# A change to a kernel

A Trainium2 kernel in raw Bass. Each change is traced through the code before it is run; then its result is given, and at the end why.

## The inputs

From the reference program:

~~~python
kernel_name = 'mk_vit_tower_postln_d1_tok_img768_r4_305197'
~~~

The reference program's inputs, by name, type and shape:

~~~text
x: float32 [32, 3, 96, 96]
L0_tok_W_proj: float32 [768, 192]
L0_tok_ln1_g: float32 [768]
L0_tok_ln1_b: float32 [768]
L0_tok_ln2_g: float32 [192]
L0_tok_ln2_b: float32 [192]
L0_attn_W_qkv: float32 [192, 576]
L0_attn_W_proj: float32 [192, 192]
L0_attn_b_proj: float32 [192]
L0_attn_temp: float32 [8, 1, 1]
L0_ffn_slot_params: float32 [192, 8, 4]
L0_ffn_scale: float32 []
L0_ffn_W_down: float32 [8, 192, 24]
L0_ffn_b_down: float32 [8, 24]
L0_ffn_W_up: float32 [8, 24, 192]
L0_ffn_b_up: float32 [8, 192]
~~~

## The kernel

This version passes the check below. Parts that the changes do not touch are left out, as marked.

~~~python
from contextlib import ExitStack
import numpy as np
import concourse.bass as bass
from concourse import mybir
F32 = mybir.dt.float32
ACT = mybir.ActivationFunctionType
ALU = mybir.AluOpType
AX = mybir.AxisListType
B, CH, IMG, PATCH = 32, 3, 96, 16
SIDE = IMG // PATCH
TOK = SIDE * SIDE
NTOK = B * TOK
D = 192
HEADS, DH = 8, D // 8
PD = CH * PATCH * PATCH
KC = PD // 128
GI = 3
NG = (B + GI - 1) // GI
F = D // 2
NE, NP = 8, 4
SL = NE * NP
HID = D // 8
HB = ((0, 4), (4, 8), (8, NG))
NEG = -1.0e30
EPS_TOK, EPS_LN, EPS_L2 = 1e-6, 1e-5, 1e-6
def images(g):
    return min(GI, B - g * GI)
def tokens(g):
    return images(g) * TOK
def build(nc, x, x_t, w_tok, ln1_g, ln1_b, ln2_g, ln2_b, g2col, b2col, w_qkv, w_proj, b_proj, temp, slots, scale,
          w_down, b_down, w_up, b_up, ident_h, imgsel_h, negmask_h, pads_h, out):
    ctx = ExitStack()
    with ctx:
        def sb(name, shape):
            return ctx.enter_context(nc.sbuf_tensor(name, shape, F32))
        def sem(name):
            return ctx.enter_context(nc.semaphore(name))
        ident = sb("ident", [128, 128])
        imgsel = sb("imgsel", [128, GI])
# ... lines 40 to 50 left out
        g2row = sb("g2row", [128, D])
# ... lines 52 to 60 left out
        spn = sb("spn", [F, 2, NP])
        spe = sb("spe", [F, 2, NP])
# ... lines 63 to 69 left out
        phalf = sb("phalf", [128, 8])
        NB = 4
        xs = sb("xs", [128, NB, PD])
# ... lines 73 to 76 left out
        y1 = sb("y1", [128, NB, D])
        xT = sb("xT", [128, KC * NTOK])
        st2 = sb("st2", [128, 2, 6])
# ... lines 80 to 103 stand in the diff
        yT = sb("yT", [F, NY, 2, GI, TOK])
        st3 = sb("st3", [128, 2, 6])
# ... lines 106 to 110 left out
        xn = sb("xn", [128, NG, D])
# ... lines 112 to 123 left out
        cT = sb("cT", [GI * SL, NG, GI * TOK])
        xt = sb("xt", [F, 2, B, NE, NP])
        hb = sb("hb", [128, 2, B, NE, NP])
        NQ = 3
        yt = sb("yt", [GI * SL, NQ, D])
        z2 = sb("z2", [128, NQ, D])
        st4 = sb("st4", [128, 2, 6])
        mv4 = sb("mv4", [128, NG, 2])
        var4 = sb("var4", [128, NG])
        rstd4 = sb("rstd4", [128, NG])
# ... lines 134 to 176 stand in the diff
        ln1_in = sem("ln1_in")
        wtok_in = sem("wtok_in")
# ... lines 179 to 182 left out
        attn_in = sem("attn_in")
        slots_in = sem("slots_in")
        experts_in = sem("experts_in")
        out_done = [sem(f"out_done{i}") for i in range(NQ)]
        cleared = sem("cleared")
        wqk_ready = sem("wqk_ready")
        wv_ready = sem("wv_ready")
        rowsum_ready = sem("rowsum_ready")
        sp_sq = sem("sp_sq")
        sp_sum = sem("sp_sum")
        sp_root = sem("sp_root")
# ... lines 194 to 196 left out
        sp_ready = sem("sp_ready")
# ... lines 198 to 207 left out
        y1_ready = sem("y1_ready")
# ... lines 209 to 212 left out
        rstd2_ready = sem("rstd2_ready")
        n_ready = sem("n_ready")
        htp_ready = sem("htp_ready")
        hT_ready = sem("hT_ready")
        rmul_ready = sem("rmul_ready")
# ... lines 218 to 220 left out
        qk_ready = sem("qk_ready")
        nrmp_ready = sem("nrmp_ready")
        nsq_ready = sem("nsq_ready")
# ... lines 224 to 235 stand in the diff
        yp_ready = sem("yp_ready")
        rden_ready = sem("rden_ready")
        y_ready = sem("y_ready")
        prp_ready = sem("prp_ready")
        z_ready = sem("z_ready")
# ... lines 241 to 248 left out
        xnT_ready = sem("xnT_ready")
        lgp_ready = sem("lgp_ready")
        lm_ready = sem("lm_ready")
# ... lines 252 to 255 left out
        eD_ready = sem("eD_ready")
        rD_ready = sem("rD_ready")
        eD_scaled = sem("eD_scaled")
        dcp_ready = sem("dcp_ready")
        dm_ready = sem("dm_ready")
        cT_ready = sem("cT_ready")
        xtlp_ready = sem("xtlp_ready")
        xt_ready = sem("xt_ready")
        hp_ready = sem("hp_ready")
        hb_ready = sem("hb_ready")
# ... lines 266 to 323 left out
        def _(pe):
            def offset():
                pe.wait_ge(ln1_in, 32)
                pe.wait_ge(wtok_in, 16)
                for kc in range(KC):
                    mm = pe.matmul(bwp(), b1[:, kc:kc + 1].broadcast_to([128, 128]), wt[:, kc, :],
                                   start=kc == 0, stop=kc == KC - 1)
                mm.then_inc(bwp_ready, 1)
            def column_means():
                pe.wait_ge(share_set, 1)
                for kc in range(KC):
                    pe.wait_ge(wg_ready, kc + 1)
                    mm = pe.matmul(csp(), share[:, :], wg[:, kc, :], start=kc == 0, stop=kc == KC - 1)
                mm.then_inc(csp_ready, 1)
            def token(g):
# ... lines 339 to 363 stand in the diff
                                   start=f == 0, stop=f == 1)
                mm.then_inc(qkp_ready, 1)
            def norms(g):
                pe.wait_ge(sq_ready, g + 1)
                if g >= 1:
                    pe.wait_ge(nsq_ready, g)
                for j in range(2):
                    for m in range(2):
                        mm = pe.matmul(nrmp(g)[:, 2 * j + m, :],
                                       sq[0:tokens(g), g % 2, j, 4 * m:4 * m + 4, :].rearrange("p h d -> p (h d)"),
                                       imgsel[0:tokens(g), 0:images(g)], start=True, stop=True)
                mm.then_inc(nrmp_ready, 1)
# ... lines 376 to 387 stand in the diff
                if g >= 1:
                    pe.wait_ge(v_ready, g)
                for m in range(2):
                    for f in range(2):
                        mm = pe.matmul(vp(g)[:, m, :], wv[:, f, 4 * m:4 * m + 4, :].rearrange("p h d -> p (h d)"),
                                       hT[:, f, t0:t0 + tokens(g)], start=f == 0, stop=f == 1)
                mm.then_inc(vp_ready, 1)
            def mix(g):
# ... lines 396 to 402 stand in the diff
                                       vT[:, m, g * GI + i, :], start=True, stop=True)
# ... lines 404 to 419 stand in the diff
                mm.then_inc(xntp_ready, 1)
# ... lines 421 to 427 stand in the diff
                                   start=f == 0, stop=f == 1)
# ... lines 429 to 451 stand in the diff
                mm.then_inc(xtlp_ready, 1)
            def hidden(b):
                i0, i1 = HB[b][0] * GI, min(B, HB[b][1] * GI)
                pe.wait_ge(xt_ready, HB[b][1])
                if b >= 2:
                    pe.wait_ge(hb_ready, b - 1)
                for n in range(NE):
                    j = n % 4
                    for f in range(2):
                        mm = pe.matmul(hp(b, i1 - i0)[32 * j:32 * j + HID, n // 4, :, :], wd[:, f, n, :],
                                       xt[:, f, i0:i1, n, :], start=f == 0, stop=f == 1,
                                       tile_position=(0, 32 * j))
                mm.then_inc(hp_ready, 1)
            def slot_out(g):
                i0, ni = g * GI, images(g)
                pe.wait_ge(hb_ready, 1 + sum(g >= e for _, e in HB[:-1]))
                if g >= 2:
                    pe.wait_ge(yt_ready, g - 1)
                for e in range(2):
                    mm = pe.matmul(ytp(g), hb[:, e, i0:i0 + ni, :, :].rearrange("p i n q -> p (i n q)"),
                                   wu[:, e, :], start=e == 0, stop=e == 1)
                mm.then_inc(ytp_ready, 1)
# ... lines 474 to 479 stand in the diff
                          start=True, stop=True).then_inc(yop_ready, 1)
# ... lines 481 to 487 stand in the diff
                if g >= 2:
                    turn_h(g - 2)
# ... lines 490 to 549 stand in the diff
                dve.wait_ge(ln1_in, 32)
                dve.wait_ge(wtok_in, 16)
                for kc in range(KC):
                    dve.tensor_scalar(wg[:, kc, :], wt[:, kc, :], g1[:, kc:kc + 1], None,
                                      ALU.mult).then_inc(wg_ready, 1)
                dve.wait_ge(wg_ready, KC)
                dve.wait_ge(csp_ready, 1)
                dve.tensor_tensor(wc[:, :, :], wg[:, :, :], csp().unsqueeze(1).broadcast_to([128, KC, D]),
# ... lines 558 to 561 left out
            def x_stats(g):
# ... lines 563 to 566 left out
                for h in range(2):
                    ins = dve.bn_stats(st1[0:n, g % 2, h, :], xs[0:n, g % NB, h * (PD // 2):(h + 1) * (PD // 2)])
# ... lines 569 to 571 left out
            def ln2_stats(g):
# ... lines 573 to 577 left out
                dve.scalar_tensor_tensor(y1[0:n, g % NB, :], tokp(g), rstd1[0:n, g:g + 1], bw[0:n, :],
                                         ALU.mult, ALU.add).then_inc(y1_ready, 1)
                dve.wait_ge(y1_ready, g + 1)
                if g >= 2:
                    dve.wait_ge(mv2_ready, g - 1)
                dve.bn_stats(st2[0:n, g % 2, :], y1[0:n, g % NB, :]).then_inc(st2_ready, 1)
                dve.wait_ge(st2_ready, g + 1)
                dve.bn_aggr(mv2[0:n, g, :], st2[0:n, g % 2, :]).then_inc(mv2_ready, 1)
# ... lines 586 to 595 stand in the diff
                for f in range(2):
                    dve.tensor_copy(wqk[:, f, :, :, :],
                                    wraw[:, f, :, :, 0:2].rearrange("p h d j -> p j h d")).then_inc(wqk_ready, 1)
# ... lines 599 to 611 stand in the diff
                dve.reciprocal(spe[:, :, :], spn[:, :, :]).then_inc(sp_inv, 1)
                dve.wait_ge(sp_inv, 1)
                for f in range(2):
                    ins = dve.tensor_tensor(spsq[:, f, :, :], spraw[:, f, :, :],
                                            spe[:, f, :].unsqueeze(1).broadcast_to([F, NE, NP]), ALU.mult)
                ins.then_inc(sp_scaled, 1)
                dve.wait_ge(sp_scaled, 1)
                for i in range(GI):
                    ins = dve.tensor_scalar(sp3[:, :, i, :, :].rearrange("p f n q -> p f (n q)"),
                                            spsq[:, :, :, :].rearrange("p f n q -> p f (n q)"),
                                            scl[:, 0:1], None, ALU.mult)
                ins.then_inc(sp_ready, 1)
            def norm_sums(g):
# ... lines 625 to 670 stand in the diff
                if g >= NY:
                    dve.wait_ge(prp_ready, g - NY + 1)
                dve.reciprocal(rden[:, g % NY, :, 0:ni], yp(g)[:, :, 0:ni, TOK]).then_inc(rden_ready, 1)
                dve.wait_ge(rden_ready, g + 1)
                dve.tensor_tensor(yT[:, g % NY, :, 0:ni, :], yp(g)[:, :, 0:ni, 0:TOK],
                                  rden[:, g % NY, :, 0:ni].unsqueeze(3).broadcast_to([F, 2, ni, TOK]),
                                  ALU.mult).then_inc(y_ready, 1)
            def residual(g):
                n = tokens(g)
                dve.wait_ge(prp_ready, g + 1)
                dve.wait_ge(r_ready, g + 1)
                dve.tensor_tensor(z[0:n, g, :], prp(g), z[0:n, g, :], ALU.add).then_inc(z_ready, 1)
                dve.wait_ge(z_ready, g + 1)
                dve.bn_stats(st3[0:n, g % 2, :], z[0:n, g, :]).then_inc(st3_ready, 1)
                dve.wait_ge(st3_ready, g + 1)
                dve.bn_aggr(mv3[0:n, g, :], st3[0:n, g % 2, :]).then_inc(mv3_ready, 1)
            def h1(g):
# ... lines 688 to 708 left out
            def max_d(g):
                s = images(g) * SL
                dve.wait_ge(ltp_ready, g + 1)
                if g >= NX:
                    dve.wait_ge(eD_ready, g - NX + 1)
                dve.tensor_reduce(mD[0:s, g % NX:g % NX + 1], ltp(g), AX.X, ALU.max,
                                  negate=True).then_inc(mD_ready, 1)
            def scale_d(g):
                n, s = tokens(g), images(g) * SL
                dve.wait_ge(eD_ready, g + 1)
                dve.wait_ge(eC_ready, g + 1)
                dve.reciprocal(rC[0:n, g:g + 1], sC[0:n, g:g + 1])
                dve.reciprocal(rD[0:s, g:g + 1], sD[0:s, g:g + 1]).then_inc(rD_ready, 1)
                dve.wait_ge(rD_ready, g + 1)
                dve.tensor_scalar(eD[0:s, g % NX, 0:n], eD[0:s, g % NX, 0:n], rD[0:s, g:g + 1], None,
                                  ALU.mult).then_inc(eD_scaled, 1)
            def take_d(g):
                n, s = tokens(g), images(g) * SL
                dve.wait_ge(dcp_ready, g + 1)
# ... lines 728 to 739 stand in the diff
                if g >= NQ:
                    dve.wait_ge(yop_ready, g - NQ + 1)
                dve.tensor_tensor(yt[0:s, g % NQ, :], ytp(g), bu[0:s, :], ALU.add).then_inc(yt_ready, 1)
            def last_residual(g):
                n = tokens(g)
                dve.wait_ge(yop_ready, g + 1)
                dve.scalar_tensor_tensor(z2[0:n, g % NQ, :], yop(g), rC[0:n, g:g + 1], z[0:n, g, :],
                                         ALU.mult, ALU.add).then_inc(z2_ready, 1)
                dve.wait_ge(z2_ready, g + 1)
                dve.bn_stats(st4[0:n, g % 2, :], z2[0:n, g % NQ, :]).then_inc(st4_ready, 1)
                dve.wait_ge(st4_ready, g + 1)
                dve.bn_aggr(mv4[0:n, g, :], st4[0:n, g % 2, :]).then_inc(mv4_ready, 1)
            def last_norm(g):
                n = tokens(g)
                dve.wait_ge(rstd4_ready, g + 1)
                if g >= NQ:
                    dve.wait_ge(out_done[g % NQ], 16 * (g // NQ))
                dve.tensor_scalar(o4[0:n, g % NQ, :], z2[0:n, g % NQ, :], mv4[0:n, g, 0:1],
                                  rstd4[0:n, g:g + 1], ALU.subtract, ALU.mult).then_inc(o4_ready, 1)
            token_weights()
            x_stats(0)
            for s in range(NG + 1):
                if s + 1 < NG:
                    x_stats(s + 1)
                if s < NG:
# ... lines 765 to 805 stand in the diff
                t0 = g * GI * TOK
                act.wait_ge(htp_ready, g + 1)
                for f in range(2):
                    ins = act.activation(hT[:, f, t0:t0 + tokens(g)], htp(g)[:, f, :], ACT.Identity,
                                         bias=b2[:, f:f + 1], scale=g2[:, f:f + 1])
                ins.then_inc(hT_ready, 1)
            def take_qk(g):
                n, ni = tokens(g), images(g)
# ... lines 814 to 816 left out
                if g >= NK:
                    act.wait_ge(gramp_ready, g - NK + 1)
# ... lines 819 to 829 stand in the diff
                act.activation(vT[:, :, i0:i0 + ni, 0:TOK], vp(g).rearrange("p m (i n) -> p m i n", i=ni),
                               ACT.Copy).then_inc(v_ready, 1)
            def exp_e(g):
# ... lines 833 to 841 stand in the diff
                    act.wait_ge(lgp_ready, g - NX + 1)
                act.activation(xnT[:, g % NX, :, 0:tokens(g)], xntp(g), ACT.Copy).then_inc(xnT_ready, 1)
            def exp_c(g):
                n, s = tokens(g), images(g) * SL
                act.wait_ge(mC_ready, g + 1)
                if g >= NX:
                    act.wait_ge(dcp_ready, g - NX + 1)
                act.activation(eC[0:n, g % NX, 0:s], lm[0:n, g % NX, 0:s], ACT.Exp,
                               bias=mC[0:n, g % NX:g % NX + 1], accum_out=sC[0:n, g:g + 1]).then_inc(eC_ready, 1)
            def exp_d(g):
                n, s = tokens(g), images(g) * SL
# ... lines 853 to 858 stand in the diff
                for n in range(NE):
                    r = slice(32 * (n % 4), 32 * (n % 4) + HID)
                    ins = act.activation(hb[r, n // 4, i0:i1, n, :], hp(b, i1 - i0)[r, n // 4, :, :],
# ... lines 862 to 890 stand in the diff
            pool.memset(mhalf[:, :], -0.5).then_inc(cleared, 1)
            pool.memset(phalf[:, :], 0.5)
# ... lines 893 to 900 stand in the diff
            pool.memset(hb[:, :, :, :, :], 0.0).then_inc(cleared, 1)
            pool.wait_ge(cleared, 8)
# ... lines 903 to 910 left out
            def ln2_root(g):
                n = tokens(g)
                pool.wait_ge(mv2_ready, g + 1)
                pool.tensor_scalar(var2[0:n, g:g + 1], mv2[0:n, g, 1:2], EPS_TOK, None,
                                   ALU.add).then_inc(var2_ready, 1)
                pool.wait_ge(var2_ready, g + 1)
                pool.tensor_tensor(rstd2[0:n, g:g + 1], var2[0:n, g:g + 1], mhalf[0:n, 0:1],
                                   ALU.pow).then_inc(rstd2_ready, 1)
# ... lines 919 to 925 stand in the diff
                ni = images(g)
                pool.wait_ge(nsq_ready, g + 1)
                pool.tensor_tensor(rn[:, g, :, 0:ni], nsq[:, g, :, 0:ni],
                                   mhalf[:, :].rearrange("p (j i) -> p j i", j=4)[:, :, 0:ni],
                                   ALU.pow).then_inc(rn_ready, 1)
                pool.wait_ge(rn_ready, g + 1)
                pool.tensor_tensor(rqt[:, g, :, 0:ni], rn[:, g, 0:2, 0:ni],
                                   tempc[:, :].unsqueeze(2).broadcast_to([128, 2, ni]),
                                   ALU.mult).then_inc(rqt_ready, 1)
            def ln3_root(g):
# ... lines 936 to 944 left out
            def ln4_root(g):
# ... lines 946 to 950 left out
                pool.tensor_tensor(rstd4[0:n, g:g + 1], var4[0:n, g:g + 1], mhalf[0:n, 0:1],
                                   ALU.pow).then_inc(rstd4_ready, 1)
            ln1_root(0)
            for g in range(NG):
# ... lines 955 to 976 stand in the diff
    token = np.arange(128) // TOK
    imgsel = (token[:, None] == np.arange(GI)[None, :]).astype(np.float32)
    slot = np.arange(GI * SL) // SL
    negmask = np.where(token[:, None] == slot[None, :], 0.0, NEG).astype(np.float32)
    unused = (np.arange(128) % 32 >= DH).astype(np.float32)
    pads = np.stack([unused, unused * np.float32(NEG)], axis=1).astype(np.float32)
    return {"ident": np.eye(128, dtype=np.float32), "imgsel": imgsel, "negmask": negmask, "pads": pads}
# ... lines 984 to 1021 left out
~~~

## The check

Each version is built for the chip and then run in the instruction-level simulator with its race detector on. The run must end, and the outputs must be finite and agree with the reference within bounds. A version can fail by a data race, a semaphore race, a deadlock, NaN or inf, wrong values, a read of memory that it has not written, or a refusal by the build. The simulator fills memory that was never written with NaN and refuses most reads of bytes that still belong to an earlier tile.

## Change 1, to the kernel above

~~~diff
--- before.py
+++ after.py
@@ -80,24 +80,23 @@
         mv2 = sb("mv2", [128, NG, 2])
         var2 = sb("var2", [128, NG])
         rstd2 = sb("rstd2", [128, NG])
-        NN = 4
-        n2 = sb("n2", [128, NN, D])
         z = sb("z", [128, NG, D])
         hT = sb("hT", [F, 2, NTOK])
         NK = 3
-        kp = sb("kp", [128, NK, HEADS, 32])
-        qm = sb("qm", [128, NK, GI, D])
+        qp = sb("qp", [128, NK, HEADS, 32])
+        km = sb("km", [128, NK, GI, D])
         sq = sb("sq", [128, 2, 2, HEADS, 32])
         nsq = sb("nsq", [128, NG, 4, GI])
         rn = sb("rn", [128, NG, 4, GI])
         rqt = sb("rqt", [128, NG, 2, GI])
         NS = 4
-        e1 = sb("e1", [128, NS, 2, GI, 32])
-        e2 = sb("e2", [128, NS, 2, GI, 32])
+        rkb = sb("rkb", [128, 2, 2, GI, 32])
+        sc = sb("sc", [128, 2, 2, GI, DH])
+        e2 = sb("e2", [128, NS, 2, GI, DH])
         mx = sb("mx", [128, NS, 2, GI])
         pr = sb("pr", [128, NS, 2, GI, 32])
-        PTW = 3 * DH + 32
-        pt = sb("pt", [128, NS, 2 * GI, PTW])
+        pc = sb("pc", [128, 2, 2 * GI, 32])
+        pt = sb("pt", [128, NS, 2 * GI, F])
         vT = sb("vT", [128, 2, B, TOK + 1])
         NY = 3
         rden = sb("rden", [F, NY, 2, GI])
@@ -134,43 +133,43 @@
         o4 = sb("o4", [128, NQ, D])
         ps = ctx.enter_context(nc.psum_tensor("ps", [128, 8, 512], F32))
         def csp():
-            return ps[:, 4, 0:D]
+            return ps[:, 0, 0:D]
         def bwp():
-            return ps[:, 5, 0:D]
+            return ps[:, 1, 0:D]
         def tokp(g):
-            return ps[0:tokens(g), g % 4, 0:D]
+            return ps[0:tokens(g), 6 + g % 2, 0:D]
         def htp(g):
-            return ps[0:F, 6 + g % 2, 0:2 * GI * TOK].rearrange("p (f n) -> p f n", f=2)[:, :, 0:tokens(g)]
+            return ps[0:F, 5, 0:2 * GI * TOK].rearrange("p (f n) -> p f n", f=2)[:, :, 0:tokens(g)]
         def qkp(g):
-            return ps[0:tokens(g), g % 2, 0:2 * D]
+            return ps[0:tokens(g), 0, 0:2 * D]
+        def vp(g):
+            return ps[:, 1, 0:2 * GI * TOK].rearrange("p (m n) -> p m n", m=2)[:, :, 0:tokens(g)]
         def nrmp(g):
             return ps[:, 2, 0:4 * GI].rearrange("p (j i) -> p j i", j=4)[:, :, 0:images(g)]
         def gramp(g):
-            return ps[:, 3:5, 0:GI * F].rearrange("p b (i c) -> p b i c", i=GI)
-        def vp(g):
-            return ps[:, 5, 0:2 * GI * TOK].rearrange("p (m n) -> p m n", m=2)[:, :, 0:tokens(g)]
+            return ps[:, 3, 0:2 * GI * DH].rearrange("p (m i e) -> p m i e", m=2, i=GI)[:, :, 0:images(g), :]
         def yp(g):
-            return ps[0:F, 6, 0:2 * GI * (TOK + 1)].rearrange("p (m i n) -> p m i n", m=2, i=GI)
+            return ps[0:F, 4, 0:2 * GI * (TOK + 1)].rearrange("p (m i n) -> p m i n", m=2, i=GI)
         def prp(g):
-            return ps[0:tokens(g), 7, 0:D]
+            return ps[0:tokens(g), 4, 0:D]
         def xntp(g):
-            return ps[0:F, g % 2, 0:2 * GI * TOK].rearrange("p (f n) -> p f n", f=2)[:, :, 0:tokens(g)]
+            return ps[0:F, 5, 0:2 * GI * TOK].rearrange("p (f n) -> p f n", f=2)[:, :, 0:tokens(g)]
         def lgp(g):
-            return ps[0:tokens(g), 2, 0:images(g) * SL]
+            return ps[0:tokens(g), 6, 0:images(g) * SL]
         def ltp(g):
-            return ps[0:images(g) * SL, 3, 0:tokens(g)]
+            return ps[0:images(g) * SL, 6, 0:tokens(g)]
         def dp(g):
-            return ps[0:tokens(g), 4 + g % 2, 0:images(g) * SL]
+            return ps[0:tokens(g), 7, 0:images(g) * SL]
         def cp(g):
-            return ps[0:images(g) * SL, 4 + g % 2, 128:128 + tokens(g)]
+            return ps[0:images(g) * SL, 7, 128:128 + tokens(g)]
         def xtlp(g):
-            return ps[0:F, 6 + g % 2, 0:2 * GI * SL].rearrange("p (f s) -> p f s", f=2)[:, :, 0:images(g) * SL]
+            return ps[0:F, 7, 0:2 * GI * SL].rearrange("p (f s) -> p f s", f=2)[:, :, 0:images(g) * SL]
         def hp(b, ni):
             return ps[:, b % 2, 0:2 * ni * NP].rearrange("p (e i s) -> p e i s", e=2, i=ni)
         def ytp(g):
             return ps[0:images(g) * SL, 2 + g % 2, 0:D]
         def yop(g):
-            return ps[0:tokens(g), 4 + g % 2, 0:D]
+            return ps[0:tokens(g), (4, 1)[g % 2], 0:D]
         x_in = [sem(f"x_in{g}") for g in range(NG)]
         xT_in = [sem(f"xT_in{g}") for g in range(NG)]
         ident_in = sem("ident_in")
@@ -224,12 +223,13 @@
         rn_ready = sem("rn_ready")
         rqt_ready = sem("rqt_ready")
         gramp_ready = sem("gramp_ready")
-        e1_ready = sem("e1_ready")
-        e1_turned = sem("e1_turned")
+        rkb_ready = sem("rkb_ready")
+        sc_ready = sem("sc_ready")
         e2_scaled = sem("e2_scaled")
         mx_ready = sem("mx_ready")
         e2_ready = sem("e2_ready")
         pr_ready = sem("pr_ready")
+        pc_ready = sem("pc_ready")
         pt_ready = sem("pt_ready")
         vp_ready = sem("vp_ready")
         v_ready = sem("v_ready")
@@ -339,25 +339,25 @@
                 n = tokens(g)
                 o = g * GI * TOK * KC
                 pe.wait_ge(xT_in[g], 16)
-                if g >= 4:
-                    pe.wait_ge(y1_ready, g - 3)
+                if g >= 2:
+                    pe.wait_ge(y1_ready, g - 1)
                 for kc in range(KC):
                     mm = pe.matmul(tokp(g), xT[:, o + kc * n:o + (kc + 1) * n], wc[:, kc, :],
                                    start=kc == 0, stop=kc == KC - 1)
                 mm.then_inc(tokp_ready, 1)
             def turn_h(g):
                 pe.wait_ge(n_ready, g + 1)
-                if g >= 2:
-                    pe.wait_ge(hT_ready, g - 1)
+                if g >= 1:
+                    pe.wait_ge(hT_ready, g)
                 for f in range(2):
-                    mm = pe.transpose(htp(g)[:, f, :], n2[0:tokens(g), g % NN, f * F:(f + 1) * F],
+                    mm = pe.transpose(htp(g)[:, f, :], z[0:tokens(g), g, f * F:(f + 1) * F],
                                       ident[0:tokens(g), 0:tokens(g)])
                 mm.then_inc(htp_ready, 1)
             def qk(g):
                 t0 = g * GI * TOK
                 pe.wait_ge(hT_ready, g + 1)
-                if g >= 2:
-                    pe.wait_ge(qk_ready, g - 1)
+                if g >= 1:
+                    pe.wait_ge(qk_ready, g)
                 for f in range(2):
                     mm = pe.matmul(qkp(g), hT[:, f, t0:t0 + tokens(g)],
                                    wqk[:, f, :, :, :].rearrange("p j h d -> p (j h d)"),
@@ -376,12 +376,13 @@
             def gram(g):
                 pe.wait_ge(qk_ready, g + 1)
                 if g >= 1:
-                    pe.wait_ge(e1_ready, g)
+                    pe.wait_ge(e2_scaled, g)
                 for m in range(2):
-                    mm = pe.matmul(gramp(g)[:, m, 0:images(g), :],
-                                   kp[0:tokens(g), g % NK, 4 * m:4 * m + 4, :].rearrange("p h d -> p (h d)"),
-                                   qm[0:tokens(g), g % NK, 0:images(g), m * F:(m + 1) * F],
-                                   start=True, stop=True)
+                    for j in range(4):
+                        h = 4 * m + j
+                        mm = pe.matmul(gramp(g)[32 * j:32 * j + 32, m, :, :], qp[0:tokens(g), g % NK, h, :],
+                                       km[0:tokens(g), g % NK, 0:images(g), DH * h:DH * h + DH],
+                                       start=True, stop=True, tile_position=(0, 32 * j))
                 mm.then_inc(gramp_ready, 1)
             def values(g):
                 t0 = g * GI * TOK
@@ -396,7 +397,7 @@
                 pe.wait_ge(pt_ready, g + 1)
                 pe.wait_ge(v_ready, g + 1)
                 if g >= 1:
-                    pe.wait_ge(y_ready, g)
+                    pe.wait_ge(z_ready, g)
                 for m in range(2):
                     for i in range(images(g)):
                         mm = pe.matmul(yp(g)[:, m, i, :], pt[:, g % NS, GI * m + i, 0:F],
@@ -404,16 +405,14 @@
                 mm.then_inc(yp_ready, 1)
             def project(g):
                 pe.wait_ge(y_ready, g + 1)
-                if g >= 1:
-                    pe.wait_ge(z_ready, g)
                 for m in range(2):
                     mm = pe.matmul(prp(g), yT[:, g % NY, m, 0:images(g), :].rearrange("p i n -> p (i n)"),
                                    wp[:, m, :], start=m == 0, stop=m == 1)
                 mm.then_inc(prp_ready, 1)
             def turn_xn(g):
                 pe.wait_ge(xn_ready, g + 1)
-                if g >= 2:
-                    pe.wait_ge(xnT_ready, g - 1)
+                if g >= 1:
+                    pe.wait_ge(xnT_ready, g)
                 for f in range(2):
                     mm = pe.transpose(xntp(g)[:, f, :], xn[0:tokens(g), g, f * F:(f + 1) * F],
                                       ident[0:tokens(g), 0:tokens(g)])
@@ -421,7 +420,7 @@
             def logits(g):
                 pe.wait_ge(xnT_ready, g + 1)
                 if g >= 1:
-                    pe.wait_ge(lm_ready, g)
+                    pe.wait_ge(eD_ready, g)
                 for f in range(2):
                     mm = pe.matmul(lgp(g), xnT[:, g % NX, f, 0:tokens(g)],
                                    sp3[:, f, 0:images(g), :, :].rearrange("p i n q -> p (i n q)"),
@@ -429,23 +428,19 @@
                 mm.then_inc(lgp_ready, 1)
             def turn_l(g):
                 pe.wait_ge(lm_ready, g + 1)
-                if g >= 1:
-                    pe.wait_ge(eD_ready, g)
                 pe.transpose(ltp(g), lm[0:tokens(g), g % NX, 0:images(g) * SL],
                              ident[0:tokens(g), 0:tokens(g)]).then_inc(ltp_ready, 1)
             def turn_dc(g):
                 n, s = tokens(g), images(g) * SL
                 pe.wait_ge(eD_scaled, g + 1)
                 pe.wait_ge(eC_ready, g + 1)
-                if g >= 2:
-                    pe.wait_ge(dm_ready, g - 1)
-                    pe.wait_ge(cT_ready, g - 1)
+                if g >= 1:
+                    pe.wait_ge(xt_ready, g)
                 pe.transpose(dp(g), eD[0:s, g % NX, 0:n], ident[0:s, 0:s])
                 pe.transpose(cp(g), eC[0:n, g % NX, 0:s], ident[0:n, 0:n]).then_inc(dcp_ready, 1)
             def slot_in(g):
                 pe.wait_ge(dm_ready, g + 1)
-                if g >= 2:
-                    pe.wait_ge(xt_ready, g - 1)
+                pe.wait_ge(cT_ready, g + 1)
                 for f in range(2):
                     mm = pe.matmul(xtlp(g)[:, f, :], xn[0:tokens(g), g, f * F:(f + 1) * F],
                                    dm[0:tokens(g), g % NX, 0:images(g) * SL], start=True, stop=True)
@@ -474,6 +469,10 @@
             def combine(g):
                 pe.wait_ge(yt_ready, g + 1)
                 pe.wait_ge(cT_ready, g + 1)
+                if g == 0:
+                    pe.wait_ge(z_ready, NG)
+                if g == 1:
+                    pe.wait_ge(hb_ready, 2)
                 if g >= 2:
                     pe.wait_ge(z2_ready, g - 1)
                 pe.matmul(yop(g), cT[0:images(g) * SL, g, 0:tokens(g)], yt[0:images(g) * SL, g % NQ, :],
@@ -481,7 +480,7 @@
             offset()
             column_means()
             pe.wait_ge(wc_ready, 1)
-            for g in range(NG):
+            for g in range(NG - 2):
                 token(g)
                 if g == 2:
                     pe.wait_ge(ident_in, 16)
@@ -490,60 +489,76 @@
             pe.wait_ge(wqk_ready, 2)
             pe.wait_ge(wv_ready, 2)
             pe.wait_ge(masks_in, 48)
-            pe.wait_ge(y1_ready, NG)
             pe.wait_ge(bw_ready, 1)
-            for s in range(NG + 5):
+            for s in range(NG + 3):
                 if s < NG:
                     qk(s)
-                if s < 2:
-                    turn_h(NG - 2 + s)
+                if s == 0:
+                    token(NG - 2)
+                    turn_h(NG - 4)
+                if s == 3:
+                    pe.wait_ge(sp_ready, 1)
+                    pe.wait_ge(y1_ready, NG)
+                if s >= 3:
+                    logits(s - 3)
+                if s < NG:
+                    norms(s)
+                if s == NG:
+                    pe.wait_ge(experts_in, 16 * (3 + 4))
+                    pe.wait_ge(qk_ready, NG)
+                    hidden(0)
+                if s > NG:
+                    slot_out(4 * (s - NG - 1))
+                    slot_out(4 * (s - NG - 1) + 1)
+                if s >= 3:
+                    turn_l(s - 3)
+                if s < NG:
+                    values(s)
+                if s == NG:
+                    pe.wait_ge(v_ready, NG)
+                    hidden(1)
+                if s == 0:
+                    token(NG - 1)
+                    turn_h(NG - 3)
+                if s == 1:
+                    turn_h(NG - 2)
+                    turn_h(NG - 1)
+                    pe.wait_ge(attn_in, 32)
+                if s > NG:
+                    combine(4 * (s - NG - 1))
+                    slot_out(4 * (s - NG - 1) + 2)
                 if 1 <= s <= NG:
-                    norms(s - 1)
+                    mix(s - 1)
+                if s >= 3:
+                    turn_dc(s - 3)
+                if s > NG:
+                    combine(4 * (s - NG - 1) + 1)
+                    slot_out(4 * (s - NG - 1) + 3)
+                if s < NG:
+                    gram(s)
+                if s >= 3:
+                    slot_in(s - 3)
+                if s > NG:
+                    combine(4 * (s - NG - 1) + 2)
+                if 1 <= s <= NG:
+                    project(s - 1)
                 if s == 2:
                     pe.wait_ge(hT_ready, NG)
                 if 2 <= s < NG + 2:
-                    values(s - 2)
-                    gram(s - 2)
-                if 4 <= s < NG + 4:
-                    mix(s - 4)
-                if s == 5:
-                    pe.wait_ge(attn_in, 32)
-                if s >= 5:
-                    project(s - 5)
-            pe.wait_ge(sp_ready, 1)
-            pe.wait_ge(qk_ready, NG)
-            pe.wait_ge(nsq_ready, NG)
-            pe.wait_ge(e1_ready, NG)
-            pe.wait_ge(v_ready, NG)
-            pe.wait_ge(y_ready, NG)
-            for s in range(NG + 4):
-                if s < NG:
-                    turn_xn(s)
-                if 1 <= s <= NG:
-                    logits(s - 1)
-                if 2 <= s <= NG + 1:
-                    turn_l(s - 2)
-                if 3 <= s <= NG + 2:
-                    turn_dc(s - 3)
-                if s == 4:
-                    pe.wait_ge(z_ready, NG)
-                if s >= 4:
-                    slot_in(s - 4)
-            pe.wait_ge(experts_in, 16 * (3 + 4))
-            pe.wait_ge(xnT_ready, NG)
-            hidden(0)
-            hidden(1)
-            pe.wait_ge(lm_ready, NG)
-            pe.wait_ge(eD_ready, NG)
-            pe.wait_ge(dm_ready, NG)
-            pe.wait_ge(cT_ready, NG)
-            for s in range(NG + 1):
-                if s == 1:
-                    hidden(2)
-                if s < NG:
-                    slot_out(s)
-                if s >= 1:
-                    combine(s - 1)
+                    turn_xn(s - 2)
+                if s == NG:
+                    pe.wait_ge(nsq_ready, NG)
+                    pe.wait_ge(e2_scaled, NG)
+                if s == NG + 1:
+                    combine(3)
+            hidden(2)
+            slot_out(8)
+            combine(7)
+            slot_out(9)
+            combine(8)
+            slot_out(10)
+            combine(9)
+            combine(10)
         @block.vector
         def _(dve):
             def token_weights():
@@ -586,10 +601,7 @@
             def ln2_norm(g):
                 n = tokens(g)
                 dve.wait_ge(rstd2_ready, g + 1)
-                if g >= NN:
-                    dve.wait_ge(htp_ready, g - NN + 1)
-                    dve.wait_ge(rmul_ready, g - NN + 1)
-                dve.tensor_scalar(n2[0:n, g % NN, :], y1[0:n, g % NB, :], mv2[0:n, g, 0:1],
+                dve.tensor_scalar(z[0:n, g, :], y1[0:n, g % NB, :], mv2[0:n, g, 0:1],
                                   rstd2[0:n, g:g + 1], ALU.subtract, ALU.mult).then_inc(n_ready, 1)
             def weights():
                 dve.wait_ge(wqkv_in, 16)
@@ -599,13 +611,14 @@
                 dve.wait_ge(cleared, 8)
                 for f in range(2):
                     dve.tensor_copy(wv[:, f, :, 0:DH], wraw[:, f, :, :, 2]).then_inc(wv_ready, 1)
-            def slot_weights():
+            def slot_sums():
                 dve.wait_ge(slots_in, 32)
                 dve.tensor_tensor(spsq[:, :, :, :], spraw[:, :, :, :], spraw[:, :, :, :],
                                   ALU.mult).then_inc(sp_sq, 1)
                 dve.wait_ge(sp_sq, 1)
                 dve.tensor_reduce(spn[:, :, :], spsq[:, :, :, :].rearrange("p f n q -> p f q n"),
                                   AX.X, ALU.add).then_inc(sp_sum, 1)
+            def slot_scale():
                 dve.wait_ge(sp_root, 1)
                 dve.tensor_scalar(spn[:, :, :], spe[:, :, :], EPS_L2, None, ALU.add).then_inc(sp_eps, 1)
                 dve.wait_ge(sp_eps, 1)
@@ -625,46 +638,38 @@
                 dve.wait_ge(nrmp_ready, g + 1)
                 dve.tensor_scalar(nsq[:, g, :, 0:images(g)], nrmp(g), pads[:, 0:1], None,
                                   ALU.add).then_inc(nsq_ready, 1)
-            def heads(g):
+            def scales(g):
                 ni = images(g)
-                dve.wait_ge(gramp_ready, g + 1)
                 dve.wait_ge(rn_ready, g + 1)
-                if g >= NS:
-                    dve.wait_ge(e1_turned, g - NS + 1)
-                for j in range(4):
-                    r = slice(32 * j, 32 * j + 32)
-                    ins = dve.tensor_tensor(
-                        e1[r, g % NS, :, 0:ni, 0:DH], gramp(g)[r, :, 0:ni, DH * j:DH * j + DH],
-                        rn[r, g, 2:4, 0:ni].unsqueeze(3).broadcast_to([32, 2, ni, DH]), ALU.mult)
-                ins.then_inc(e1_ready, 1)
-            def rows_e(g):
+                if g >= 2:
+                    dve.wait_ge(e2_scaled, g - 1)
+                dve.transpose(rkb[:, g % 2, :, 0:ni, :],
+                              rn[:, g, 2:4, 0:ni].unsqueeze(3).broadcast_to([128, 2, ni, 32])).then_inc(rkb_ready, 1)
+                dve.wait_ge(rkb_ready, g + 1)
+                dve.wait_ge(rqt_ready, g + 1)
+                dve.tensor_tensor(sc[:, g % 2, :, 0:ni, :], rkb[:, g % 2, :, 0:ni, 0:DH],
+                                  rqt[:, g, :, 0:ni].unsqueeze(3).broadcast_to([128, 2, ni, DH]),
+                                  ALU.mult).then_inc(sc_ready, 1)
+            def scores(g):
                 ni = images(g)
                 s = g % NS
-                v = e2[:, s, :, 0:ni, 0:DH]
-                dve.wait_ge(e1_ready, g + 1)
+                v = e2[:, s, :, 0:ni, :]
+                dve.wait_ge(gramp_ready, g + 1)
+                dve.wait_ge(sc_ready, g + 1)
                 if g >= NS:
                     dve.wait_ge(pr_ready, g - NS + 1)
-                dve.transpose(e2[:, s, :, :, :].rearrange("p m i e -> p (m i e)"),
-                              e1[:, s, :, :, :].rearrange("p m i e -> p (m i e)")).then_inc(e1_turned, 1)
-                dve.wait_ge(e1_turned, g + 1)
-                dve.wait_ge(rqt_ready, g + 1)
-                dve.tensor_tensor(v, v, rqt[:, g, :, 0:ni].unsqueeze(3).broadcast_to([128, 2, ni, DH]),
-                                  ALU.mult).then_inc(e2_scaled, 1)
+                dve.tensor_tensor(v, gramp(g), sc[:, g % 2, :, 0:ni, :], ALU.mult).then_inc(e2_scaled, 1)
                 dve.wait_ge(e2_scaled, g + 1)
                 dve.tensor_reduce(mx[:, s, :, 0:ni], v, AX.X, ALU.max).then_inc(mx_ready, 1)
                 dve.wait_ge(mx_ready, g + 1)
                 dve.tensor_tensor(v, v, mx[:, s, :, 0:ni].unsqueeze(3).broadcast_to([128, 2, ni, DH]),
                                   ALU.subtract).then_inc(e2_ready, 1)
-            def blocks(g):
-                s = g % NS
+            def turn_p(g):
                 dve.wait_ge(pr_ready, g + 1)
-                if g >= NS:
-                    dve.wait_ge(yp_ready, g - NS + 1)
-                for j in range(4):
-                    r = slice(32 * j, 32 * j + 32)
-                    ins = dve.transpose(pt[r, s, :, DH * j:DH * j + 32],
-                                        pr[r, s, :, :, :].rearrange("p m i e -> p (m i) e"))
-                ins.then_inc(pt_ready, 1)
+                if g >= 2:
+                    dve.wait_ge(pt_ready, g - 1)
+                dve.transpose(pc[:, g % 2, :, :].rearrange("p b d -> p (b d)"),
+                              pr[:, g % NS, :, :, :].rearrange("p m i e -> p (m i e)")).then_inc(pc_ready, 1)
             def y_norm(g):
                 ni = images(g)
                 dve.wait_ge(yp_ready, g + 1)
@@ -728,12 +733,6 @@
                 if g >= NX:
                     dve.wait_ge(xtlp_ready, g - NX + 1)
                 dve.tensor_copy(dm[0:n, g % NX, 0:s], dp(g)).then_inc(dm_ready, 1)
-                dve.tensor_copy(cT[0:s, g, 0:n], cp(g)).then_inc(cT_ready, 1)
-            def take_slots(g):
-                i0, ni = g * GI, images(g)
-                dve.wait_ge(xtlp_ready, g + 1)
-                dve.tensor_copy(xt[:, :, i0:i0 + ni, :, :].rearrange("p f i n q -> p f (i n q)"),
-                                xtlp(g)).then_inc(xt_ready, 1)
             def slot_bias(g):
                 s = images(g) * SL
                 dve.wait_ge(ytp_ready, g + 1)
@@ -765,41 +764,68 @@
                     ln2_stats(s)
                 if s == 2:
                     weights()
-                if s >= 1:
+                if 1 <= s < NG - 1:
                     ln2_norm(s - 1)
-            slot_weights()
-            for s in range(1, NG + 7):
+                if s == NG - 2:
+                    slot_sums()
+                if s == NG - 1:
+                    ln2_norm(NG - 3)
+                    norm_sums(0)
+                if s >= NG - 1:
+                    ln2_norm(s - 1)
+            scales(0)
+            for s in range(1, NG + 3):
                 if s <= NG:
-                    norm_sums(s - 1)
+                    scores(s - 1)
+                if s >= 3:
+                    mask_logits(s - 3)
+                if s <= NG:
+                    turn_p(s - 1)
+                if s < NG:
+                    norm_sums(s)
+                if s == 2:
+                    slot_scale()
+                if s >= 3:
+                    max_d(s - 3)
                 if 2 <= s < NG + 2:
-                    heads(s - 2)
-                    rows_e(s - 2)
-                if 3 <= s < NG + 3:
-                    blocks(s - 3)
-                if 4 <= s < NG + 4:
-                    y_norm(s - 4)
-                if 5 <= s < NG + 5:
-                    residual(s - 5)
-                if s >= 6 and s - 6 < NG:
-                    h1(s - 6)
-            for s in range(NG + 5):
+                    h1(s - 2)
+                if s >= 3:
+                    scale_d(s - 3)
+                if s > NG:
+                    slot_bias(4 * (s - NG - 1))
+                    slot_bias(4 * (s - NG - 1) + 1)
+                if s <= NG:
+                    y_norm(s - 1)
+                if s > NG:
+                    last_residual(4 * (s - NG - 1))
+                    slot_bias(4 * (s - NG - 1) + 2)
+                if s >= 3:
+                    take_d(s - 3)
                 if s < NG:
-                    mask_logits(s)
-                if 1 <= s <= NG:
-                    max_d(s - 1)
-                if 2 <= s <= NG + 1:
-                    scale_d(s - 2)
-                if 3 <= s <= NG + 2:
-                    take_d(s - 3)
-                if 4 <= s <= NG + 3:
-                    take_slots(s - 4)
-            for s in range(NG + 2):
-                if s < NG:
-                    slot_bias(s)
-                if 1 <= s <= NG:
-                    last_residual(s - 1)
-                if s >= 2:
-                    last_norm(s - 2)
+                    scales(s)
+                if s > NG:
+                    last_norm(4 * (s - NG - 1))
+                    last_residual(4 * (s - NG - 1) + 1)
+                    slot_bias(4 * (s - NG - 1) + 3)
+                    last_norm(4 * (s - NG - 1) + 1)
+                    last_residual(4 * (s - NG - 1) + 2)
+                    last_norm(4 * (s - NG - 1) + 2)
+                if s <= NG:
+                    residual(s - 1)
+                if s == NG + 1:
+                    last_residual(3)
+                    last_norm(3)
+            slot_bias(8)
+            last_residual(7)
+            slot_bias(9)
+            last_norm(7)
+            last_residual(8)
+            slot_bias(10)
+            last_norm(8)
+            last_residual(9)
+            last_norm(9)
+            last_residual(10)
+            last_norm(10)
         @block.scalar
         def _(act):
             def take_h(g):
@@ -819,11 +845,10 @@
                 p = qkp(g).rearrange("p (j h d) -> p (j h) d", j=2, h=HEADS)
                 act.activation(sq[0:n, g % 2, :, :, 0:DH].rearrange("p j h d -> p (j h) d"), p,
                                ACT.Square).then_inc(sq_ready, 1)
-                act.activation(kp[0:n, g % NK, :, 0:DH], p[:, HEADS:2 * HEADS, :], ACT.Copy)
                 for i in range(ni):
-                    ins = act.activation(qm[0:n, g % NK, i, :], qkp(g)[:, 0:D], ACT.Copy,
-                                         scale=imgsel[0:n, i:i + 1])
-                ins.then_inc(qk_ready, 1)
+                    act.activation(km[0:n, g % NK, i, :], qkp(g)[:, D:2 * D], ACT.Copy,
+                                   scale=imgsel[0:n, i:i + 1])
+                act.activation(qp[0:n, g % NK, :, 0:DH], p[:, 0:HEADS, :], ACT.Copy).then_inc(qk_ready, 1)
             def take_v(g):
                 i0, ni = g * GI, images(g)
                 act.wait_ge(vp_ready, g + 1)
@@ -833,9 +858,17 @@
                 ni = images(g)
                 act.wait_ge(e2_ready, g + 1)
                 if g >= NS:
-                    act.wait_ge(pt_ready, g - NS + 1)
-                act.activation(pr[:, g % NS, :, 0:ni, 0:DH], e2[:, g % NS, :, 0:ni, 0:DH], ACT.Exp,
+                    act.wait_ge(pc_ready, g - NS + 1)
+                act.activation(pr[:, g % NS, :, 0:ni, 0:DH], e2[:, g % NS, :, 0:ni, :], ACT.Exp,
                                bias=pads[:, 1:2]).then_inc(pr_ready, 1)
+            def place_p(g):
+                act.wait_ge(pc_ready, g + 1)
+                if g >= NS:
+                    act.wait_ge(yp_ready, g - NS + 1)
+                for j in range(4):
+                    r = slice(32 * j, 32 * j + 32)
+                    ins = act.activation(pt[r, g % NS, :, DH * j:DH * j + DH], pc[r, g % 2, :, 0:DH], ACT.Copy)
+                ins.then_inc(pt_ready, 1)
             def take_xn(g):
                 act.wait_ge(xntp_ready, g + 1)
                 if g >= NX:
@@ -853,6 +886,16 @@
                 act.wait_ge(mD_ready, g + 1)
                 act.activation(eD[0:s, g % NX, 0:n], ltp(g), ACT.Exp,
                                bias=mD[0:s, g % NX:g % NX + 1], accum_out=sD[0:s, g:g + 1]).then_inc(eD_ready, 1)
+            def take_c(g):
+                n, s = tokens(g), images(g) * SL
+                act.wait_ge(dcp_ready, g + 1)
+                act.wait_ge(dm_ready, g + 1)
+                act.activation(cT[0:s, g, 0:n], cp(g), ACT.Copy).then_inc(cT_ready, 1)
+            def take_slots(g):
+                i0, ni = g * GI, images(g)
+                act.wait_ge(xtlp_ready, g + 1)
+                act.activation(xt[:, :, i0:i0 + ni, :, :].rearrange("p f i n q -> p f (i n q)"),
+                               xtlp(g), ACT.Copy).then_inc(xt_ready, 1)
             def gelu(b):
                 i0, i1 = HB[b][0] * GI, min(B, HB[b][1] * GI)
                 act.wait_ge(hp_ready, b + 1)
@@ -862,29 +905,40 @@
                                          ACT.Gelu, bias=bd[r, n // 4:n // 4 + 1])
                 ins.then_inc(hb_ready, 1)
             act.wait_ge(ln2_in, 32)
-            for g in range(NG - 2):
+            for g in range(NG - 4):
                 take_h(g)
             act.wait_ge(masks_in, 48)
             act.wait_ge(cleared, 8)
             for s in range(NG + 3):
-                if s < 2:
-                    take_h(NG - 2 + s)
+                if 1 <= s <= NG:
+                    exp_e(s - 1)
+                if s >= 3:
+                    exp_c(s - 3)
+                if 1 <= s <= NG:
+                    place_p(s - 1)
                 if s < NG:
                     take_qk(s)
+                if s == 0:
+                    take_h(NG - 4)
+                if s < NG:
+                    take_v(s)
+                if s == 0:
+                    take_h(NG - 3)
+                if s == 1:
+                    take_h(NG - 2)
+                    take_h(NG - 1)
+                if s >= 3:
+                    exp_d(s - 3)
+                    take_c(s - 3)
+                    take_slots(s - 3)
+                if s == NG:
+                    act.wait_ge(experts_in, 16 * (3 + 4))
+                    gelu(0)
                 if 2 <= s < NG + 2:
-                    take_v(s - 2)
-                if s >= 3:
-                    exp_e(s - 3)
-            for s in range(NG + 2):
-                if s < NG:
-                    take_xn(s)
-                if 1 <= s <= NG:
-                    exp_c(s - 1)
-                if s >= 2:
-                    exp_d(s - 2)
-            act.wait_ge(experts_in, 16 * (3 + 4))
-            for b in range(len(HB)):
-                gelu(b)
+                    take_xn(s - 2)
+                if s == NG:
+                    gelu(1)
+            gelu(2)
         @block.gpsimd
         def _(pool):
             pool.memset(share[:, :], 1.0 / PD).then_inc(share_set, 1)
@@ -893,8 +947,7 @@
             pool.memset(wv[:, :, :, :], 0.0).then_inc(cleared, 1)
             pool.memset(wu[:, :, :], 0.0).then_inc(cleared, 1)
             pool.memset(sq[:, :, :, :, :], 0.0)
-            pool.memset(kp[:, :, :, :], 0.0).then_inc(cleared, 1)
-            pool.memset(e1[:, :, :, :, :], 0.0)
+            pool.memset(qp[:, :, :, :], 0.0).then_inc(cleared, 1)
             pool.memset(pr[:, :, :, :, :], 0.0).then_inc(cleared, 1)
             pool.memset(pt[:, :, :, :], 0.0).then_inc(cleared, 1)
             pool.memset(vT[:, :, :, TOK:TOK + 1], 1.0).then_inc(cleared, 1)
@@ -919,7 +972,8 @@
             def keep_h(g):
                 n = tokens(g)
                 pool.wait_ge(n_ready, g + 1)
-                pool.tensor_tensor(z[0:n, g, :], n2[0:n, g % NN, :], g2row[0:n, :], ALU.mult).then_inc(rmul_ready, 1)
+                pool.wait_ge(htp_ready, g + 1)
+                pool.tensor_tensor(z[0:n, g, :], z[0:n, g, :], g2row[0:n, :], ALU.mult).then_inc(rmul_ready, 1)
                 pool.wait_ge(rmul_ready, g + 1)
                 pool.tensor_tensor(z[0:n, g, :], z[0:n, g, :], b2row[0:n, :], ALU.add).then_inc(r_ready, 1)
             def qk_root(g):
@@ -955,22 +1009,21 @@
                 if g + 1 < NG:
                     ln1_root(g + 1)
                 ln2_root(g)
-                if g == 1:
+                if g == NG - 2:
                     pool.wait_ge(rows_in, 48)
                     pool.tensor_tensor(b2row[:, :], b2row[:, :], bprow[:, :], ALU.add).then_inc(rowsum_ready, 1)
-                    pool.wait_ge(rowsum_ready, 1)
-                if g >= 1:
-                    keep_h(g - 1)
-            keep_h(NG - 1)
             pool.wait_ge(attn_in, 32)
-            pool.wait_ge(sp_sum, 1)
-            pool.tensor_tensor(spe[:, :, :], spn[:, :, :],
-                               phalf[0:F, :].rearrange("p (f q) -> p f q", f=2), ALU.pow).then_inc(sp_root, 1)
-            for s in range(NG + 4):
+            pool.wait_ge(rowsum_ready, 1)
+            for s in range(NG + 1):
                 if s < NG:
                     qk_root(s)
-                if s >= 4:
-                    ln3_root(s - 4)
+                    keep_h(s)
+                if s == 0:
+                    pool.wait_ge(sp_sum, 1)
+                    pool.tensor_tensor(spe[:, :, :], spn[:, :, :],
+                                       phalf[0:F, :].rearrange("p (f q) -> p f q", f=2), ALU.pow).then_inc(sp_root, 1)
+                if s >= 1:
+                    ln3_root(s - 1)
             for g in range(NG):
                 ln4_root(g)
 def constants():
~~~

### Trace

1. Hunks in order.
 - Buffers: `n2`, `kp`, `qm`, `e1` go; `qp`, `km`, `rkb`, `sc`, `pc` come; `e2` and `pt` narrow.
 - PSUM map: token banks 6/7; `htp`/`xntp` 5; `qkp` 0; `vp` 1; `nrmp` 2; `gramp` 3; `yp`/`prp` 4; `lgp`/`ltp` 6; `dp`/`cp`/`xtlp` 7; `yop` 4 or 1.
 - Semaphores: `e1_*` become `rkb_ready`, `sc_ready`, `pc_ready`.
 - PE: waits for the single-buffered banks, `gram` in column tiles, phases merged into one loop.
 - DVE: `ln2_norm` writes `z`; `scales`, `scores`, `turn_p` are new; `take_slots` leaves; loops are re-cut.
 - ACT: `km`, `qp`, `place_p`, `take_c`, `take_slots`; loops merged.
 - Pool: one memset fewer, `keep_h` in place on `z`, new loop order.

2. Constants: `NG = (32 + 2) // 3 = 11`, with 3 images and 108 tokens per group, and 2 images (72 tokens) in group 10.

3. Gram and its scale. Does the new order still give query rows and key columns? The stationary `qp[..., h, :]` has 32 columns, 24 filled and 8 zero from `memset(qp)`. The moving `km` slice is [tokens, ni, 24], so `gramp` holds [32j+d, m, i, e], with q on rows and k on columns. `rkb` transposes a broadcast of `rn[:, g, 2:4]` in 32x32 blocks, so row d, column e receives rn of partition 32j+e, the key norm. `sc` multiplies by `rqt`, the per-partition query factor. The product equals the old one. Matmuls with `tile_position=(0, 32*j)` write different quadrants, and the two m halves accumulate nothing across each other, so `start=True` clearing bits harms nothing. Bank 3 is reused behind `pe.wait_ge(e2_scaled, g)`. This is consistent.

4. Probabilities. `pr` has 32 columns with 24..31 zero; unused rows are exp(-1e30) = 0. `turn_p` yields pc[32j+e, block, d]. `place_p` copies columns 0..23 to pt columns 24j..24j+23, four disjoint blocks in width F = 96, the rest zero from the memset. `pc` has two slots and its reuse waits `pt_ready >= g-1`, set by `place_p(g-2)`. `pr` reuse waits `pc_ready >= g-3`; `pt` reuse waits `yp_ready >= g-3`. Closed.

5. The `cleared` count: does losing the `e1` memset shift it? That memset carried no increment. Increments left: mhalf, wv, wu, qp, pr, pt, vT, hb, which is 8, as `cleared, 8` asks.

6. Early bank reuse. `qkp(0)` over `csp` follows `wc_ready`; `vp` over `bwp` follows `bw_ready`. `lgp` and `dp` in the token banks follow `pe.wait_ge(y1_ready, NG)` at s == 3. `xntp` follows `hT_ready, NG` at s == 2. `prp` over `yp` follows `y_ready, g+1`, and the next `yp` follows `z_ready, g`. Closed.

7. `z` in place. `ln2_norm(g)` writes `z[0:n, g, :]` and increments `n_ready`. `turn_h(g)` waits `n_ready >= g+1` and reads it. `keep_h(g)` waits `n_ready` and `htp_ready >= g+1` before overwriting. One write per group would make this chain sound. Is there exactly one write per group?

8. DVE loop `for s in range(NG + 1)`, s = 0..11:
 - `if 1 <= s < NG - 1: ln2_norm(s - 1)` means s = 1..9, hence groups 0..8. At s = 9 it runs `ln2_norm(8)`; `n_ready` = 9.
 - `if s == NG - 2: slot_sums()` also runs at s = 9.
 - `if s == NG - 1` is s = 10: `ln2_norm(NG - 3)` is `ln2_norm(8)` once more; `n_ready` = 10. Then `norm_sums(0)`.
 - `if s >= NG - 1`: s = 10 runs `ln2_norm(9)` (`n_ready` = 11), s = 11 runs `ln2_norm(10)` (`n_ready` = 12).
 Group 8 is therefore normalised twice, and every later count is one high.

9. Is the second write of `z[:, 8, :]` ordered against its readers? PE at s = 0 issues `qk(0)`, `token(9)`, `turn_h(7)`, `norms(0)`, `values(0)`, `token(10)`, `turn_h(8)`. `turn_h(8)` needs `n_ready >= 9`, already met by the first write, and `hT_ready >= 8`. The DVE reaches its second write after `ln2_stats(10)`, which depends on `token(10)`, the instruction group just before `turn_h(8)`. `ln2_norm` itself waits only `rstd2_ready, g + 1`; the old waits on `htp_ready` and `rmul_ready` were removed with `n2`. Nothing makes the DVE wait for `htp_ready >= 9`, and nothing makes PE wait for the second write. PE read and DVE write of the same SBUF bytes are unordered. The Trainium skill's overview says engines run in parallel and synchronise only through semaphores, so this is a data race.

10. Can the values hide it? The second write uses the same y1 slot (8 % 4 = 0; no group 12 exists) and the same statistics, so it stores equal values unless Pool's `keep_h(8)` has already changed z. Equal bytes do not create an order for a race detector.

11. The shifted count. `turn_h(9)` waits `n_ready >= 10`, which the repeat of group 8 supplies before `ln2_norm(9)` writes `z[:, 9, :]`. `turn_h(10)` waits 11, supplied by `ln2_norm(9)`, before group 10 is written. Could another chain order group 9? PE passes `norms(1)`, which waits `nsq_ready >= 1`; that is `norm_sums(0)`, issued before `ln2_norm(9)`, so it does not cover the write. These reads are unordered with their writes too, and could meet unwritten bytes. In time, `ln2_norm(9)` follows `norm_sums(0)` at once while PE still has `values(1)` to do, so a NaN read is less likely than the race.

12. Does something hang before s = 10? `token(9)` needs `y1_ready >= 8` and `token(10)` needs 9, both from DVE steps that come earlier. `norms(0)` needs `take_qk(0)`, which ACT reaches after `take_h(0..6)`, matching PE's `turn_h(0..6)`. `hT_ready >= 8` comes from `take_h(7)` right after `take_qk(0)`. `slot_sums` needs only DMA input. No cycle appears up to there, so the faulty stretch is reached.

13. Weighing. The arithmetic, the bank plan and the new slot guards hold. The repeated `ln2_norm(8)` rewrites `z` with no order against `turn_h(8)` and releases `turn_h(9)` and `turn_h(10)` one step early. The unordered accesses to `z` hold on every schedule; an unwritten read or wrong values are only possible consequences. The forecast is a data race on `z` between DVE and PE.

Verdict before the run: it fails with a data race (chance of passing: 3 in 100).

### Result

The version failed with a data race.

~~~text
RaceCondition: Single-core race (core 0)
WRITE(z) without proper synchronization with prior op READ(z) which is PE instruction #105, but this WRITE is only synchronized with PE instructions through #104.
Prior Instruction I-291 :  PE Matmult wait:S[hT_ready]>=8 out=[dt.float32@ps_set+2560:[[4096, 96], [1, 108]]] in=[dt.float32@ident_set:[[128, 108], [1, 108]], dt.float32@z_set+1536:[[2112, 108], [1, 96]]] start_tensor_calc=True stop_tensor_calc=True is_transpose=True tile_size=(128, 128) tile_position=(0, 0) 
Current Instruction I-1244 : DVE TensorScalarPtr wait:S[rstd2_ready]>=9 out=[dt.float32@z_set+1536:[[2112, 108], [1, 192]]] in=[dt.float32@y1_set:[[768, 108], [1, 192]], dt.float32@mv2_set+16:[[22, 108], [1, 1]], dt.float32@rstd2_set+8:[[11, 108], [1, 1]]] op0=AluOpType.subtract reverse0=False op1=AluOpType.mult reverse1=False apply_transpose=False is_tensor_scalar_addr=False is_scalar_tensor_tensor=False is_tensor_tensor_scan=False negate_second_output=False  update:S[n_ready]++1
Prior Instruction Traceback:
  File
~~~

## Trying a fix

Steps 8 and 9 found this fault. The message's write of z at offset 1536 (8 * 192), waiting `rstd2_ready` >= 9, is the DVE's repeated `ln2_norm(8)`. PE #105, waiting `hT_ready` >= 8, is the `turn_h(8)` read. The traceback is cut.

~~~diff
--- before.py
+++ after.py
@@ -765,5 +765,5 @@
                 if s == 2:
                     weights()
-                if 1 <= s < NG - 1:
+                if 1 <= s < NG - 2:
                     ln2_norm(s - 1)
                 if s == NG - 2:
~~~

Groups 0 to 7 are normalised at s = 1 to 8, groups 8 and 9 at s = 10, group 10 at s = 11: one write each, and `n_ready` ends at 11. `turn_h(8)` now waits until s = 10. The DVE needs only `token(10)` and `norms(0)` for `ln2_norm(8)` and `ln2_norm(9)`, and PE issues both before `turn_h(8)`, so no cycle appears. The late merged loops, never reached before, and the left-out waits remain the risk. Chance of passing: 88 in 100.

The patched version passed the check.

The run confirms that the narrowed range, with one write of `z` per group, passes; the patched version was not run on a chip. The patch cures the fault: `turn_h(8)` now waits for the write at s = 10. It gives up the earlier normalisation of group 8, which now comes behind `ln2_stats(10)`. Removing `ln2_norm(NG - 3)` at s = 10 would also leave one write per group.

## Why change 1 failed

The message gives the rule: a write must be synchronised with an earlier read of the same bytes by another engine. Before the change `if s >= 1:` issued each `ln2_norm` once, and a slot of `n2` was reused only behind `htp_ready` and `rmul_ready`.

On a chip (not run) the reported write should store the bytes already there: `y1` and the statistics are unchanged, and `keep_h(8)` comes later, behind `qk_root(8)`. The shifted count should not strike either. Before `turn_h(9)`, PE's `norms(1)` waits for `sq_ready` at 2, which comes from `take_qk(1)`. ACT issues that after `exp_e(0)` has waited for `e2_ready`, which DVE raises in `scores(0)`, after `ln2_norm(10)`.

The trace in hindsight. The trace's forecast was right. Step 8 decided it by counting the calls, and step 9 named the pair the message prints. Step 11 is false where it calls the reads of groups 9 and 10 unordered with their writes: `norms(1)` also waits for `sq_ready` at 2, and through `take_qk(1)`, `exp_e(0)` and `scores(0)` that wait orders both reads after `ln2_norm(10)`. Step 13 repeats the error where it calls an unwritten read or wrong values possible consequences: those two reads are ordered, and the second write to group 8 stores equal bytes. Step 9 leans on the left-out head of `ln2_stats`, where the wait on the token matmul would likely stand; the message fits it.

The exception left open in step 10 closes in the code: `keep_h(8)` follows `qk_root(8)`, which needs `nsq_ready` at 9, while the second write precedes even `norm_sums(0)`. Step 11's early release of `turn_h(9)` and `turn_h(10)` follows from the count but is not in the message; the patched version lacks it, through the same changed bound.

To carry over. When a change re-cuts a loop into ranges and single-step cases, list the group each call handles at the boundary trips; a group done twice can rewrite a buffer that is still being read, and every later wait on the count it raises can be met one step early.
